# A change to a kernel

A Trainium2 kernel in raw Bass. Each change is traced through the code before it is run; then its result is given, and at the end why.

## The inputs

From the reference program:

~~~python
kernel_name = 'mk_decoder_postln_d1_seqx_r4_2c579a'
~~~

The reference program's inputs, by name, type and shape:

~~~text
x: float32 [8, 512, 256]
ctx_1024: float32 [8, 1024, 256]
L0_attn_Wq: float32 [1024, 256]
L0_attn_Wk: float32 [1024, 256]
L0_attn_Wv: float32 [256, 256]
L0_attn_Wdl: float32 [192, 256]
L0_attn_Wdt: float32 [16, 256]
L0_attn_Wout: float32 [256, 256]
L0_attn_A_log: float32 [16]
L0_attn_dt_bias: float32 [16]
L0_attn_Lp: float32 [16, 12]
L0_attn_ln_g: float32 [256]
L0_attn_ln_b: float32 [256]
L0_xattn_Wq: float32 [256, 256]
L0_xattn_Wk: float32 [256, 256]
L0_xattn_Wv: float32 [256, 256]
L0_xattn_Wo: float32 [256, 256]
L0_xattn_bo: float32 [256]
L0_ffn_gate_w: float32 [32, 256]
L0_ffn_gate_b: float32 [32]
L0_ffn_w1: float32 [32, 257, 1024]
L0_ffn_w2: float32 [32, 1025, 256]
~~~

## The kernel

This version passes the check below. Parts that the changes do not touch are left out, as marked.

~~~python
from contextlib import ExitStack
import numpy as np
import concourse.bass as bass
from concourse import mybir
F32 = mybir.dt.float32
BF16 = mybir.dt.bfloat16
ALU = mybir.AluOpType
ACT = mybir.ActivationFunctionType
AX_X = mybir.AxisListType.X
P = 128
B, T, D = 8, 512, 256
H, S, HD = 16, 64, 16
LV = 12
KV = 1024
# ... lines 15 to 33 left out
def jobs(names):
    return {n: k for k, n in enumerate(names)}
# ... lines 36 to 61 left out
def prologue(nc, sh, dram):
    with ExitStack() as ctx:
# ... lines 64 to 87 left out
        def _(sp):
# ... lines 89 to 101 left out
        def _(pool):
# ... lines 103 to 112 left out
        def _(pe):
# ... lines 114 to 129 left out
        def _(dve):
# ... lines 131 to 158 left out
        def _(act):
# ... lines 160 to 171 left out
        last = nc.vector.bn_aggr(mv[:, g, :], stats[:, g, :])
    return last
SECTIONS = ("pro", "first", "mid", "last", "tail")
class Lane:
    def __init__(self, lists, slots):
# ... lines 177 to 179 left out
        self.per_batch = n["mid"]
        assert self.per_batch % slots == 0
        self.start = {"pro": 0, "first": n["pro"], "mid": n["pro"] + n["first"]}
        self.start["last"] = self.start["mid"] + (B - 2) * n["mid"]
# ... lines 184 to 187 left out
    def count(self, sec, b, name):
        return self.latest(sec, b, (name, 0))
    def latest(self, sec, b, *needs):
        k = self.start[sec] + 1 + max(self.position(sec, name) + added for name, added in needs if name is not None)
        return k + (b - 1) * self.per_batch if sec == "mid" else k
    def position(self, sec, name):
        if name[0] == "before":
            return self.index["mid"][name[1:]] - self.per_batch
        return self.index[sec][name]
def sections(eng, body):
    body("pro", 0)
    body("first", 0)
    with eng.Fori(1, B - 1) as b:
        body("mid", b)
    body("last", B - 1)
    body("tail", B)
def flags(sec):
    return sec not in ("pro", "tail"), sec in ("mid", "last", "tail"), sec in ("first", "mid")
def sa_pair(sec, i, lag):
    now, prev, _ = flags(sec)
    p = i - lag
    return (p if now else None) if p >= 0 else (p + PAIRS if prev else None)
def sa_jobs(section):
    now, prev, nxt = flags(section)
# ... lines 212 to 214 left out
    for i in range(PAIRS if now else 5):
# ... lines 216 to 220 left out
        if i == 2 and nxt:
# ... lines 222 to 235 left out
def self_attention(nc, sh, dram):
    with ExitStack() as ctx:
# ... lines 238 to 279 left out
        act_full, act_evac = sem("sa_act_full"), sem("sa_act_evac")
        dve_full, dve_evac = sem("sa_dve_full"), sem("sa_dve_evac")
# ... lines 282 to 290 left out
        def _(sp):
# ... lines 292 to 300 left out
            def body(sec, b):
                now, prev, nxt = flags(sec)
                if now and nxt:
                    sp.wait_ge(act_full, SA_ACT.count(sec, b, ("qk", 0)))
                    sp.dma_start(xtv[:], x_of(b + 1)).then_inc(xv_loaded, 16)
                    sp.wait_ge(act_full, SA_ACT.count(sec, b, ("qk", PAIRS - 1)))
# ... lines 307 to 310 left out
        def _(pe):
            def body(sec, b):
                now, prev, nxt = flags(sec)
                def before(i, name):
                    return (name, i - 1) if i else ("before", name, PAIRS - 1)
                def take_a(name, after=None):
                    pe.wait_ge(act_evac, SA_ACT.latest(sec, b, (name, 0), (after, ACT_SLOTS)))
                    return psA[:, SA_ACT.slot(sec, name)]
                def take_v(name):
                    pe.wait_ge(dve_evac, SA_DVE.count(sec, b, name))
                    return psV[:, SA_DVE.slot(sec, name)]
                def evacuated_a(name):
                    pe.wait_ge(act_evac, SA_ACT.latest(sec, b, (name, ACT_SLOTS)))
# ... lines 324 to 346 left out
                for i in range(PAIRS if now else 5):
                    p = sa_pair(sec, i, 0)
                    if p is not None:
# ... lines 350 to 352 left out
                        for n, w in enumerate((wq, wk)):
# ... lines 354 to 365 left out
                    if p is not None:
                        out = take_a(("state", i), after=before(i, "ktok"))
                        pe.wait_ge(vp_ready, b * PAIRS + (i - 2 + 1))
                        for g, (s0, n) in enumerate(((0, 8), (4, 4), (8, 4), (12, 3))):
# ... lines 370 to 391 left out
                    if p is not None:
                        out = take_v(("far", i))
                        evacuated_a(("state", i))
                        for g, (s0, n) in enumerate(((0, 3), (3, 4), (7, 4), (11, 5))):
# ... lines 396 to 409 left out
                    if i == 2 and nxt:
# ... lines 411 to 427 left out
        def _(act):
            def body(sec, b):
                now, prev, nxt = flags(sec)
                bn = b + 1 if now else 0
                def full(name):
                    act.wait_ge(act_full, SA_ACT.count(sec, b, name))
                    return psA[:, SA_ACT.slot(sec, name)]
                def evacuate_values():
                    if now:
                        act.wait_ge(v_copied, b + 1)
                    for n in range(2):
                        src = full(("vl", n))
                        nc.scalar.copy(VL[:, 2 * n:2 * n + 2, :], src.rearrange("p (g c) -> p g c", c=BANK)[:, :, 0:NV]
                                       ).then_inc(act_evac, 1)
# ... lines 442 to 459 left out
                if sec == "pro":
                    act.nop().then_inc(act_evac, ACT_SLOTS)
# ... lines 462 to 467 left out
                for i in range(PAIRS):
                    if now:
                        src = full(("qk", i))
# ... lines 471 to 474 left out
                        last.then_inc(act_evac, 1)
                    if i < (PAIRS if now else 6) and sa_pair(sec, i, 2) is not None:
                        src = full(("state", i))[:, 0:512].rearrange("q (s c) -> q s c", c=32)
# ... lines 478 to 481 left out
                        last.then_inc(act_evac, 1)
                    if sa_pair(sec, i, 1) is not None:
                        nc.scalar.copy(Kt[:], full(("ktok", i))[:, 0:T]).then_inc(act_evac, 1)
                    if sa_pair(sec, i, 2) is not None:
                        nc.scalar.copy(nearT[:].rearrange("q h t -> q (h t)"), full(("near", i))[:, 0:2 * P]
                                       ).then_inc(act_evac, 1)
                    if i == 5 and prev:
                        normalise(0)
                    if i == 2 and nxt:
                        evacuate_values()
                    if i == 2 and prev:
                        nc.scalar.copy(YT[:, 1, :], full(("yT", 1))[:, 0:T]).then_inc(act_evac, 1)
                    if i == 3 and nxt:
                        level_exponentials()
                    if i == 4 and nxt:
                        distances()
                    if i == 6 and nxt:
                        decays()
                    if i == 7 and now:
                        nc.scalar.copy(YT[:, 0, :], full(("yT", 0))[:, 0:T]).then_inc(act_evac, 1)
# ... lines 502 to 505 left out
        def _(pool):
# ... lines 507 to 509 left out
            for n, c in enumerate(coefficients):
# ... lines 511 to 517 left out
            def body(sec, b):
                now, prev, nxt = flags(sec)
# ... lines 520 to 524 left out
                def level_logits():
                    pool.wait_ge(act_evac, SA_ACT.count(sec, b, ("vl", 1)) + ACT_SLOTS)
# ... lines 527 to 566 left out
                def decay_factors():
                    decb = sh.dec[:, :, :, bass.ds(b * H, H)]
                    for n, (level, mask) in enumerate(((0, M6A), (0, M6B), (1, M7))):
# ... lines 570 to 574 left out
                def copy_values():
                    if prev:
                        pool.wait_ge(act_full, SA_ACT.count(sec, b, ("near", 1)))
# ... lines 578 to 596 left out
                for i in range(PAIRS):
# ... lines 598 to 605 left out
                    if i == 3 and nxt:
                        level_logits()
                        differences()
                    if i in POLY and nxt:
# ... lines 610 to 612 left out
        def _(dve):
# ... lines 614 to 616 left out
            def body(sec, b):
                now, prev, nxt = flags(sec)
                bn = b + 1 if now else 0
                def full(name):
                    dve.wait_ge(dve_full, SA_DVE.count(sec, b, name))
                    return psV[:, SA_DVE.slot(sec, name)]
# ... lines 623 to 657 left out
                def output_factors():
# ... lines 659 to 662 left out
                    for n, (level, mask) in enumerate(((0, U6A), (0, U6B), (1, U7))):
# ... lines 664 to 668 left out
                if sec == "pro":
                    dve.nop().then_inc(dve_evac, DVE_SLOTS)
# ... lines 671 to 676 left out
                for i in range(PAIRS):
                    p = sa_pair(sec, i, 3)
                    if p is not None:
                        yv = Y[:].rearrange("p g (h c) -> p h g c", c=HD)
                        near = full(("nearT", i))[:, 0:2 * P].rearrange("p (h g c) -> p h g c", h=2, c=BLK)
                        for hh in range(2):
                            last = nc.vector.tensor_tensor(yv[:, 2 * p + hh], yv[:, 2 * p + hh], near[:, hh, :, 0:HD], ALU.add)
                        last.then_inc(dve_evac, 1)
# ... lines 685 to 687 left out
                    if p is not None:
                        nc.vector.tensor_tensor(
                            Wn[:, p % 2], full(("score", i))[:, 0:2 * G * BLK].rearrange("p (g h s) -> p h g s", g=G, h=2),
                            NEAR[:, 2 * p:2 * p + 2], ALU.mult).then_inc(dve_evac, 1)
# ... lines 692 to 698 left out
                    if p is not None:
                        src = full(("far", i))
# ... lines 701 to 704 left out
                        ).then_inc(dve_evac, 1)
                        dve.drain()
                        yp = Y[:, :, 32 * p:32 * p + 32]
                        nc.vector.tensor_reduce(yp, tmp[:, :, 0:3, :].rearrange("p g s c -> p g c s"), AX_X, ALU.add)
# ... lines 709 to 717 left out
                    if i == 2 and nxt:
                        spread_sums()
                    if i in (3, 4) and prev:
                        for g in (2 * i - 6, 2 * i - 5):
                            src = full(("out", g))
                            nc.vector.tensor_tensor(o[:, g, :], src[:, 0:D], xb[:, g, :], ALU.add).then_inc(dve_evac, 1)
# ... lines 724 to 736 left out
                    if i == 7 and nxt:
# ... lines 738 to 748 left out
        names = [f"n{k}" for k in range(len(shape))]
        sizes = {n: v for n, v in zip(names[1:], shape[1:])}
        ap = ap.bitcast(BF16) if dt == BF16 else ap
        return ap if len(shape) == 1 else ap.rearrange(f"p ({' '.join(names)}) -> p {' '.join(names)}", **sizes)
def load_group_weights(sp, sh, dram, which, n, e0):
    dst = sh.w1[n][:] if which == 1 else sh.w2[n][:]
    dst = dst.rearrange("p (e c) -> p e c", e=EG)
    for j in range(EG):
        e = bass.ds(e0 + j, 1)
        if which == 1:
            src = dram["w1"][e, 0:D, :].rearrange("o (p k) n -> p (o k n)", k=KD)
        else:
            src = dram["w2"][e, 0:F, :].rearrange("o (p c) n -> p (o c n)", c=FC)
        sp.dma_start(dst[:, j, :], src).then_inc((sh.w1_loaded if which == 1 else sh.w2_loaded)[n], 16)
QUADS, KT = 4, KV // P
STEPS = QUADS * KT
LEAD = 12
TAIL_STEPS = 20
CA_SCALE = HD ** -0.5
ROWS = 6 * HD
Q_PARTS = (0, 0, 1, 0, 2, 1)
K_PARTS = (0, 1, 0, 2, 0, 1)
def max_step(pos):
    return [("m", pos, k) for k in range(4)], ([("nmT", pos // KT - 1)] if pos % KT == 0 and pos else [])
def ca_jobs(section):
    a, v = [], []
    if section == "pro":
        a = ["x1T", "q", ("k", 0), ("k", 1), ("v", 0)]
        for pos in range(LEAD):
            m, n = max_step(pos)
            v += m + n
        return a, v
    now, prev, nxt = section != "tail", section != "first", section in ("first", "mid")
    for s in range(STEPS if now else TAIL_STEPS):
        if now:
            a += [("s", s, 0), ("s", s, 1)]
            if s == 2:
                a.append(("v", 1))
        if prev:
            if s == 2:
                v.append(("otr", 3))
            if s == 4:
                a.append("oT")
            if s in (6, 7):
                v += [("wo", 2 * (s - 6)), ("wo", 2 * (s - 6) + 1)]
            if s == 12:
                a.append("x2T")
            v += {13: ["lg"], 17: ["p8T"], 18: ["mg"], 19: ["mT"]}.get(s, [])
        if now and s % KT == 2 and s > KT:
            v.append(("otr", s // KT - 1))
        if nxt:
            a += {5: ["x1T"], 7: [("k", 0)], 10: [("k", 1)], 13: ["q"], 20: [("v", 0)]}.get(s, [])
        if now:
            m, n = max_step(s + LEAD)
            if nxt or s + LEAD < STEPS:
                v += m
            if nxt or s + LEAD <= STEPS:
                v += n
    return a, v
CA_ACT = Lane({s: ca_jobs(s)[0] for s in SECTIONS}, 2)
CA_DVE = Lane({s: ca_jobs(s)[1] for s in SECTIONS}, 3)
def per_batch(sec, b, n, k):
    return b * n + k
def cross_attention(nc, sh, dram):
    with ExitStack() as ctx:
        def sb(name, shape, dt=F32):
            return ctx.enter_context(nc.sbuf_tensor(name, shape, dt))
        def sem(name):
            return ctx.enter_context(nc.semaphore(name))
        early, half, scores, values = Region(sh.w1[0]), Region(sh.w2[0]), Region(sh.w1[1]), Region(sh.w2[1])
        KP, QP = early.take(2, 3, KV, dt=BF16), early.take(2, 3, T, dt=BF16)
        R, cT, wq = early.take(KV), early.take(KD, KV), early.take(KD, D)
        Kst, Qst = zip(*((r.take(8, KV, dt=BF16), r.take(8, T, dt=BF16)) for r in (half, scores)))
        x1T, xs = half.take(KD, T), half.take(G, D)
        wk, wv = scores.take(KD, D), scores.take(KD, D)
        Vc = values.take(KT, H, BLK)
        Pr = values.take(4, 2 * T)
        wo, zero = sb("cwo", [P, KD, D]), sb("zero", [P, 1])
        gw = sb("gw", [P, KD, E])
        gb, bo = sb("gb", [E, 1]), sb("bo", [P, D])
        x2T, oT = sb("x2T", [P, KD, T]), sb("oT", [P, KD, T])
        mx = sb("mx", [P, 2, 16, 2])
        nm, nr = sb("nm", [P, 16]), sb("nr", [P, 16])
        NM = sb("NM", [P, 8, 16], BF16)
        nmT = sb("nmT", [48, P], BF16)
        OT = sb("OT", [P, T])
        rec = sb("rec", [P, G, 4])
        O = sb("O", [P, G, D])
        o2 = sb("o2", [P, G, D])
        stats, mv, rstd = sb("cstats", [P, G, 6]), sb("cmv", [P, G, 2]), sb("crstd", [P, G, 1])
# ... lines 839 to 844 left out
        psV = ctx.enter_context(nc.psum_tensor("cpsV", [P, 3, BANK], F32))
        acc = ctx.enter_context(nc.psum_tensor("cacc", [P, BANK], F32))
        qk_loaded, w_loaded, ctx_loaded, zeroed = sem("ca_wqk"), sem("ca_w"), sem("ca_ctx"), sem("ca_zeroed")
        act_full, act_evac = sem("ca_act_full"), sem("ca_act_evac")
        dve_full, dve_evac = sem("ca_dve_full"), sem("ca_dve_evac")
# ... lines 850 to 852 left out
        av_done, acc_evac, o_ready = sem("ca_av_done"), sem("ca_acc_evac"), sem("ca_o_ready")
# ... lines 854 to 856 left out
        def parts(eng, ops, n, count):
            eng.wait_ge(whole_ready, count)
            if n < 2:
                high, mid, low, r = KP[:, n, 0, :], KP[:, n, 1, :], KP[:, n, 2, :], R[:]
            else:
                high, mid, low = QP[:, :, 0, :], QP[:, :, 1, :], QP[:, :, 2, :]
# ... lines 863 to 868 left out
            ops.tensor_tensor(mid, r, zeros, ALU.add)
            eng.drain()
            ops.tensor_tensor(low, r, mid, ALU.subtract)
# ... lines 872 to 875 left out
        def _(sp):
# ... lines 877 to 888 left out
            def stack_max(b, q):
                sp.wait_ge(nmt_ready, b * QUADS + q + 1)
                sp.dma_start(Qst[q // 2][ROWS:ROWS + 3, 4 * (q % 2):4 * (q % 2) + 4, :].rearrange("p h t -> p (h t)"),
                             nmT[:]).then_inc(nm_stacked, 16)
            def body(sec, b):
                now, prev, nxt = flags(sec)
# ... lines 895 to 897 left out
                if now:
                    if prev:
                        sp.wait_ge(act_full, CA_ACT.count(sec, b, ("s", 0, 1)))
                    stack(b, 1)
                    if nxt:
                        sp.wait_ge(act_full, CA_ACT.count(sec, b, ("v", 1)))
                        sp.dma_start(cT[:], ctx_b(b + 1)).then_inc(ctx_loaded, 16)
                    else:
                        sp.wait_ge(stacked, b * 384 + 384)
                        sp.wait_ge(act_full, CA_ACT.count(sec, b, ("v", 1)))
# ... lines 908 to 910 left out
                    if not nxt:
                        sp.wait_ge(act_full, CA_ACT.count(sec, b, ("s", 16, 1)))
                        load_group_weights(sp, sh, dram, 2, 0, 0)
                    if nxt:
                        sp.wait_ge(act_full, CA_ACT.count(sec, b, ("s", 16, 1)))
# ... lines 916 to 919 left out
                if now:
                    stack_max(b, 3)
                    if nxt:
                        stack_max(b + 1, 0)
                    else:
                        sp.wait_ge(act_full, CA_ACT.count(sec, b, ("s", STEPS - 1, 1)))
                        load_group_weights(sp, sh, dram, 1, 1, EG)
                        sp.wait_ge(av_done, B * STEPS)
# ... lines 928 to 931 left out
        def _(pe):
            def body(sec, b):
                now, prev, nxt = flags(sec)
                def take_a(name, after=None):
                    pe.wait_ge(act_evac, CA_ACT.latest(sec, b, (name, 0), (after, 2)))
                    return psA[:, CA_ACT.slot(sec, name)]
                def take_v(name, after=None):
                    pe.wait_ge(dve_evac, CA_DVE.latest(sec, b, (name, 0), (after, 3)))
                    return psV[:, CA_DVE.slot(sec, name)]
                def evacuated_a(name):
                    pe.wait_ge(act_evac, CA_ACT.count(sec, b, name) + 2)
# ... lines 943 to 954 left out
                                                    cT[:, k, n * BANK:(n + 1) * BANK], start=(k == 0), stop=(k == KD - 1))
                    last.then_inc(act_full, 1)
                def project_q():
                    out = take_a("q", after="x1T")
                    for hk in range(2):
                        for k in range(KD):
                            last = nc.tensor.matmul(out[:, hk * T:(hk + 1) * T], wq[:, k, hk * P:(hk + 1) * P], x1T[:, k, :],
                                                    start=(k == 0), stop=(k == KD - 1))
                    last.then_inc(act_full, 1)
                def project_v(hv):
                    out = take_a(("v", hv))
                    for c in range(KT):
                        for k in range(KD):
                            last = nc.tensor.matmul(out[:, c * P:(c + 1) * P], cT[:, k, c * P:(c + 1) * P],
                                                    wv[:, k, hv * P:(hv + 1) * P], start=(k == 0), stop=(k == KD - 1))
                    last.then_inc(act_full, 1)
                def max_scores(pos, *ks):
                    q = pos // KT % QUADS
                    if pos % KT == 0 and q % 2 == 0 and 0 in ks:
                        pe.wait_ge(stacked, ((b + pos // STEPS) * 2 + q // 2 + 1) * 192)
                    for k in ks:
                        out = take_v(max_step(pos)[0][k])
                        hh = 4 * (q % 2) + pos % KT // 2
                        g, half = 2 * (pos % 2) + k // 2, k % 2
                        nc.tensor.matmul(out, Qst[q // 2][0:ROWS, hh, g * P:(g + 1) * P],
                                         Kst[q // 2][0:ROWS, hh, half * BANK:(half + 1) * BANK],
                                         start=True, stop=True).then_inc(dve_full, 1)
                def max_transpose(pos):
                    for name in max_step(pos)[1]:
                        done = (pos // KT - 1)
                        pe.wait_ge(nm_ready, b * QUADS + done + 1)
# ... lines 986 to 1005 stand in the diff
                    if sec == "last":
                        return CA_ACT.start["last"] - CA_ACT.per_batch + CA_ACT.index["mid"][("v", 0)] + 1 + 2
                    back = len(CA_ACT.index["mid"]) - CA_ACT.index["mid"][("v", 0)]
                    return CA_ACT.start["mid"] + (b - 1) * CA_ACT.per_batch - back + 1 + 2
                def o_transposes(bb, q):
                    out = take_v(("otr", q))
                    pe.wait_ge(acc_evac, bb * QUADS + q + 2)
                    for g in range(G):
                        last = nc.tensor.transpose(out[:, g * P:(g + 1) * P], OT[:, g * P:(g + 1) * P], sh.ident[:])
                    last.then_inc(dve_full, 1)
                if sec == "pro":
                    transpose_x("x1T", sh.x[:, 0:G, :])
                    pe.wait_ge(qk_loaded, 16 * 2)
                    project_q()
                    pe.wait_ge(ctx_loaded, 16)
                    project_k(0)
                    project_k(1)
                    pe.wait_ge(w_loaded, 16 * 5)
                    project_v(0)
                    pe.wait_ge(zeroed, 4)
                    for pos in range(LEAD):
                        max_scores(pos, 0, 1, 2, 3)
                        max_transpose(pos)
# ... lines 1029 to 1034 stand in the diff
                        for pp in range(2):
                            out = take_a(("s", s, pp))
                            for n in range(2):
                                hh = 4 * (q % 2) + 2 * pp + n
                                last = nc.tensor.matmul(out[:, n * T:(n + 1) * T],
                                                        Kst[q // 2][0:ROWS + 3, hh, c * P:(c + 1) * P],
                                                        Qst[q // 2][0:ROWS + 3, hh, :], start=True, stop=True)
                            last.then_inc(act_full, 1)
                    if prev:
                        if s == 2:
                            o_transposes(b - 1, 3)
                        if s in (6, 7):
                            if s == 6:
                                evacuated_a("oT")
                            for g in (2 * (s - 6), 2 * (s - 6) + 1):
                                out = take_v(("wo", g))
                                for k in range(KD):
                                    last = nc.tensor.matmul(out[:, 0:D], oT[:, k, g * P:(g + 1) * P], wo[:, k, :],
                                                            start=(k == 0), stop=(k == KD - 1))
                                last.then_inc(dve_full, 1)
                        if s == 13:
                            out = take_v("lg")
                            evacuated_a("x2T")
                            for k in range(KD):
                                last = nc.tensor.matmul(out[0:E, :], gw[:, k, :], x2T[:, k, :],
                                                        start=(k == 0), stop=(k == KD - 1))
                            last.then_inc(dve_full, 1)
                        if s == 17:
                            pe.wait_ge(p8_ready, b)
                            out = take_v("p8T")
                            for g in range(G):
                                last = nc.tensor.transpose(out[:, g * P:(g + 1) * P], P8p[:, g * P:(g + 1) * P],
                                                           sh.ident[:])
                            last.then_inc(dve_full, 1)
                        if s == 18:
                            out = take_v("mg", after="p8T")
                            for g in range(G):
                                last = nc.tensor.matmul(out[0:E, 0:D], P8T[:, g, :], o2[:, g, :],
                                                        start=(g == 0), stop=(g == G - 1))
                            last.then_inc(dve_full, 1)
                        if s == 19:
                            out = take_v("mT", after="mg")
                            for k in range(KD):
                                last = nc.tensor.transpose(out[:, k * P:(k + 1) * P],
                                                           mgp[:].rearrange("e (p k) -> e k p", k=KD)[:, k, :], sh.ident[:])
# ... lines 1080 to 1088 stand in the diff
                        pe.wait_ge(o_ready, b * QUADS)
                        transpose_x("oT", O)
                    if prev and s == 12:
                        pe.wait_ge(x2_ready, b)
                        transpose_x("x2T", o2)
                    if nxt:
                        if s == 5:
                            pe.wait_ge(xs_ready, b + 1)
                            transpose_x("x1T", xs)
                        if s in (7, 10):
                            if s == 7:
                                pe.wait_ge(ctx_loaded, b * 16 + 32)
                            project_k(s // 10)
                        if s == 13:
# ... lines 1103 to 1122 stand in the diff
        @block.scalar
        def _(act):
            act.nop().then_inc(act_evac, 2)
            act.nop().then_inc(acc_evac, 1)
            def body(sec, b):
                now, prev, nxt = flags(sec)
                def full(name):
                    act.wait_ge(act_full, CA_ACT.count(sec, b, name))
                    return psA[:, CA_ACT.slot(sec, name)]
                def to_rows(name, dst):
                    nc.scalar.copy(dst[:].rearrange("p k t -> p (k t)"), full(name)).then_inc(act_evac, 1)
                def evac_whole(n, name):
                    src = full(name)
                    if sec != "pro":
                        act.wait_ge(parts_ready, (b + 1) * 3 + n)
                    elif n < 2:
                        act.wait_ge(parts_ready, n + 1)
                    nc.scalar.copy(R[:], src).then_inc(act_evac, 1)
                    act.drain().then_inc(whole_ready, 1)
                def evac_k(hk):
                    evac_whole(hk, ("k", hk))
                def evac_q():
                    evac_whole(2, "q")
                def evac_v(hv):
                    src = full(("v", hv)).rearrange("p (c h d) -> p c h d", c=KT, d=HD)
                    nc.scalar.copy(Vc[:, :, 8 * hv:8 * hv + 8, 0:HD], src).then_inc(act_evac, 1)
                if sec == "pro":
                    to_rows("x1T", x1T)
                    evac_q()
                    evac_k(0)
                    evac_k(1)
# ... lines 1154 to 1156 left out
                for s in range(STEPS if now else TAIL_STEPS):
                    if now:
                        for pp in range(2):
                            src = full(("s", s, pp))
                            if pp == 0 and (s >= 2 or prev):
                                act.wait_ge(av_done, per_batch(sec, b, STEPS, s - 1))
                            nc.scalar.activation(Pr[:, (2 * s + pp) % 4, :], src, ACT.Exp, scale=CA_SCALE
                                                 ).then_inc(act_evac, 1)
# ... lines 1165 to 1176 left out
                    if nxt:
# ... lines 1178 to 1185 left out
                    if s % KT == 0 and ((now and s) or (prev and s == 0)):
                        bb, q = (b, s // KT - 1) if s else (b - 1, 3)
                        act.wait_ge(av_done, (bb * QUADS + q + 1) * KT)
# ... lines 1189 to 1191 left out
        def _(pool):
# ... lines 1193 to 1195 left out
            nc.gpsimd.memset(Vc[:, :, :, HD:HD + 1], 1.0).then_inc(zeroed, 1)
            pool.drain()
            for k in Kst:
                nc.gpsimd.memset(k[ROWS:ROWS + 32], -1.0).then_inc(zeroed, 1)
            pool.drain()
            pool.wait_ge(zeroed, 4)
            def body(sec, b):
                now, prev, nxt = flags(sec)
                if nxt:
                    nc.gpsimd.tensor_tensor(xs[:], xb(b + 1), zero[:].unsqueeze(2).broadcast_to([P, G, D]), ALU.add
                                            ).then_inc(xs_ready, 1)
                if nxt:
                    pool.wait_ge(stacked, b * 384 + 384)
                    parts(pool, nc.gpsimd, 0, b * 3 + 4)
                if prev:
                    pool.wait_ge(var, b)
                    nc.gpsimd.tensor_tensor(rstd[:, :, 0], mv[:, :, 1], sh.eps[:, 0:G], ALU.add)
                    pool.drain()
                    nc.gpsimd.tensor_tensor(rstd[:, :, 0], rstd[:, :, 0], sh.mhalf[:, 0:G], ALU.pow).then_inc(rstd_ready, 1)
                if nxt:
                    for n in (1, 2):
                        parts(pool, nc.gpsimd, n, b * 3 + (n + 4))
            sections(pool, body)
        @block.vector
        def _(dve):
            dve.nop().then_inc(dve_evac, 3)
            dve.nop().then_inc(p8_saved, 16)
            nc.vector.memset(zero[:], 0.0)
            dve.drain().then_inc(zeroed, 1)
            def body(sec, b):
                now, prev, nxt = flags(sec)
                def full(name):
                    dve.wait_ge(dve_full, CA_DVE.count(sec, b, name))
                    return psV[:, CA_DVE.slot(sec, name)]
                def max_jobs(pos, with_scores=True):
                    m, n = max_step(pos)
                    q = pos // KT % QUADS
                    if with_scores:
                        for k, name in enumerate(m):
                            row = pos % KT // 2 * 4 + 2 * (pos % 2) + k // 2
                            nc.vector.tensor_reduce(mx[:, q % 2, row, k % 2:k % 2 + 1], full(name), AX_X, ALU.max
                                                    ).then_inc(dve_evac, 1)
                    if with_scores and pos % KT == KT - 1:
                        dve.drain()
                        nc.vector.tensor_reduce(nm[:], mx[:, q % 2], AX_X, ALU.max)
                        dve.drain()
                        nc.vector.tensor_copy(NM[:, 0], nm[:])
                        dve.drain()
                        nc.vector.tensor_tensor(nr[:], nm[:], NM[:, 0], ALU.subtract)
                        dve.drain()
                        nc.vector.tensor_copy(NM[:, 1], nr[:])
                        dve.drain()
                        nc.vector.tensor_tensor(NM[:, 2], nr[:], NM[:, 1], ALU.subtract).then_inc(nm_ready, 1)
                    for name in n:
                        src = full(name)
                        g_done = b * QUADS + pos // KT - 1
                        if not (sec == "pro"):
                            dve.wait_ge(nm_stacked, g_done * 16)
                        nc.vector.tensor_copy(nmT[:], src[0:48, 0:P // 2].bitcast(BF16))
                        dve.drain().then_inc(nmt_ready, 1)
                        dve.nop().then_inc(dve_evac, 1)
                def outputs(q):
                    src = full(("otr", q)).rearrange("p (g j c) -> p g j c", g=G, c=BLK)
                    nc.vector.reciprocal(rec[:], src[:, :, :, HD])
                    dve.drain()
                    ov = O[:].rearrange("p g (h c) -> p g h c", c=HD)
                    for g in range(G):
                        last = nc.vector.tensor_tensor(ov[:, g, 4 * q:4 * q + 4], src[:, g, :, 0:HD],
                                                       rec[:, g].unsqueeze(2).broadcast_to([P, 4, HD]), ALU.mult)
                    dve.drain().then_inc(o_ready, 1)
                    dve.nop().then_inc(dve_evac, 1)
                if sec == "pro":
                    for count, n in enumerate((2, 0, 1)):
                        parts(dve, nc.vector, n, count + 1)
                    dve.wait_ge(w_loaded, 16 * 5)
                    dve.wait_ge(zeroed, 4)
                    for pos in range(LEAD):
                        max_jobs(pos)
                    return
                for s in range(STEPS if now else TAIL_STEPS):
                    if prev:
                        if s == 2:
                            outputs(3)
                        if s in (6, 7):
                            for g in (2 * (s - 6), 2 * (s - 6) + 1):
                                nc.vector.tensor_tensor(o2[:, g, :], full(("wo", g))[:, 0:D], bo[:], ALU.add
                                                        ).then_inc(dve_evac, 1)
                        if s == 8:
                            dve.drain()
                            nc.vector.tensor_tensor(o2[:], o2[:], xb(b - 1), ALU.add)
                        if s == 9:
                            dve.drain()
                            layer_norm_stats(nc, dve, o2, stats, mv).then_inc(var, 1)
                        if s == 10:
                            dve.wait_ge(rstd_ready, b)
                            for g in range(G):
                                nc.vector.tensor_scalar(o2[:, g, :], o2[:, g, :], mv[:, g, 0:1], rstd[:, g, 0:1],
                                                        ALU.subtract, ALU.mult)
                            dve.drain().then_inc(x2_ready, 1)
                        if s == 11:
                            nc.vector.tensor_copy(xb(b - 1), o2[:])
                        if s == 13:
                            nc.vector.tensor_scalar(L[:], full("lg")[0:E, :], gb[:, 0:1], None, ALU.add
                                                    ).then_inc(dve_evac, 1)
                            dve.drain()
                            nc.vector.max(m8[:], L[:])
                            dve.drain()
                            nc.vector.tensor_scalar(nm8[:], m8[:, 0:1], -1.0, None, ALU.mult)
                            nc.vector.match_replace(L2[:], m8[:], L[:], -3.0e38)
                            dve.drain().then_inc(l_ready, 1)
                        if s == 16:
                            dve.wait_ge(e_ready, b)
                            dve.wait_ge(p8_saved, b * 16)
                            nc.vector.reciprocal(rsum[:], sume[:])
                            nc.vector.tensor_tensor(P8, L[:], L2[:], ALU.subtract)
                            dve.drain()
                            nc.vector.tensor_scalar(P8, P8, rsum[:, 0:1], None, ALU.mult).then_inc(p8_ready, 1)
                        if s == 17:
                            nc.vector.tensor_copy(P8T[:], full("p8T").rearrange("p (g e) -> p g e", g=G)[:, :, 0:E]
                                                  ).then_inc(dve_evac, 1)
                        if s == 18:
                            nc.vector.tensor_copy(mg, full("mg")[0:E, 0:D]).then_inc(dve_evac, 1)
                        if s == 19:
                            nc.vector.tensor_copy(sh.mT[:, :, :, bass.ds(b - 1, 1)].rearrange("p k e o -> p k (e o)"),
                                                  full("mT")[:, 0:KD * P].rearrange("p (k e) -> p k e", k=KD)[:, :, 0:E]
                                                  ).then_inc(dve_evac, 1)
                    if now and s % KT == 2 and s > KT:
                        outputs(s // KT - 1)
                    if now and (nxt or s + LEAD <= STEPS):
                        max_jobs(s + LEAD, nxt or s + LEAD < STEPS)
            sections(dve, body)
def experts(nc, sh, dram):
    with ExitStack() as ctx:
        def sb(name, shape, dt=F32):
            return ctx.enter_context(nc.sbuf_tensor(name, shape, dt))
        def sem(name):
            return ctx.enter_context(nc.semaphore(name))
        w1 = [t[:].rearrange("p (e k f) -> p e k f", e=EG, k=KD) for t in sh.w1]
        w2 = [t[:].rearrange("p (e c d) -> p e c d", e=EG, c=FC) for t in sh.w2]
        b1r, b1T = sb("b1r", [E, F]), sb("b1T", [P, FC, E])
        mg4 = [sb(f"mg4_{n}", [P, KD, EG, BLK]) for n in range(2)]
        hS, z, hT = sb("hS", [P, F]), sb("z", [P, FC, EG, B]), sb("hT", [P, FC, EG, BLK])
        og = [sb(f"og_{n}", [P, D]) for n in range(2)]
        psH = ctx.enter_context(nc.psum_tensor("psH", [P, 2 * BANK], F32))
        psT = ctx.enter_context(nc.psum_tensor("psHT", [P, FC, P], F32))
        psO = [ctx.enter_context(nc.psum_tensor(f"psO_{n}", [P, BANK], F32)) for n in range(2)]
        psB = ctx.enter_context(nc.psum_tensor("psB", [P, BANK], F32))
        b_loaded, b1_full, zeroed, mg_ready = sem("ex_b"), sem("ex_b1"), sem("ex_zeroed"), sem("ex_mg")
        h_full, h_evac, ht_full, z_ready, h_ready = (
            sem("ex_h_full"), sem("ex_h_evac"), sem("ex_ht_full"), sem("ex_z"), sem("ex_h_ready"))
        o_full, o_evac, o_saved = sem("ex_o_full"), sem("ex_o_evac"), sem("ex_o_saved")
        block = ctx.enter_context(nc.Block())
        @block.sync
        def _(sp):
            sp.dma_start(b1r[:], dram["w1"][:, D, :]).then_inc(b_loaded, 16)
            sp.dma_start(sh.b2[:], dram["w2"][:, F, :]).then_inc(sh.b2_loaded, 16)
            for n in range(2):
                sp.dma_start(sh.p8[n][:], sh.p8_dram[:, n * T:(n + 1) * T]).then_inc(sh.p8_loaded[n], 16)
            with sp.Fori(1, GROUPS // 2) as it:
                for n in range(2):
                    sp.wait_ge(h_full, it * 2 + n + 1)
                    load_group_weights(sp, sh, dram, 1, n, it * (2 * EG) + EG * n)
                    sp.wait_ge(o_full, it * 2 + n + 1)
                    load_group_weights(sp, sh, dram, 2, n, it * (2 * EG) + EG * n)
        @block.gpsimd
        def _(pool):
# ... lines 1362 to 1370 left out
        def _(pe):
# ... lines 1372 to 1406 left out
        def _(act):
# ... lines 1408 to 1424 left out
        def _(dve):
# ... lines 1426 to 1437 left out
def combine(nc, sh, dram, out):
    with ExitStack() as ctx:
# ... lines 1440 to 1452 left out
        full, summed, var, rstd_ready, y_ready = sem("co_full"), sem("co_summed"), sem("co_var"), sem("co_rstd"), sem("co_y")
# ... lines 1454 to 1456 left out
        def _(sp):
# ... lines 1458 to 1460 left out
            with sp.Fori(0, B // 2 - 1) as it:
                for n in range(2):
                    sp.wait_ge(full, it * 2 + n + 1)
                    sp.dma_start(p8[n][:], sh.p8_dram[:, bass.ds(it * (2 * T) + (2 + n) * T, T)]).then_inc(sh.p8_loaded[n], 16)
        @block.tensor
        def _(pe):
            pe.nop().then_inc(summed, 2)
            def batch(b, n, count):
                pe.wait_ge(sh.p8_loaded[n], count * 16 + 16)
                pe.wait_ge(summed, count * 2 + n + 1)
# ... lines 1471 to 1474 left out
                last.then_inc(full, 1)
# ... lines 1476 to 1483 left out
        def _(dve):
            dve.wait_ge(sh.b2_loaded, 16)
            for n, part in enumerate((oall[:, 0:2], oall[:, 2:B])):
# ... lines 1487 to 1489 left out
            with dve.Fori(0, B // 2) as it:
                for n in range(2):
                    dve.wait_ge(full, it * 2 + n + 1)
# ... lines 1493 to 1498 left out
        def _(pool):
# ... lines 1500 to 1511 left out
        def _(act):
# ... lines 1513 to 1527 left out
def decoder_layer(nc, dram, out):
    sh = Shared()
    with ExitStack() as ctx:
# ... lines 1531 to 1544 left out
        with ExitStack() as weights:
            sh.w1, sh.w2 = ([weights.enter_context(nc.sbuf_tensor(f"w{k}_{n}", [P, WCOLS], F32)) for n in range(2)]
# ... lines 1547 to 1584 left out
~~~

## The check

Each version is built for the chip and then run in the instruction-level simulator with its race detector on. The run must end, and the outputs must be finite and agree with the reference within bounds. A version can fail by a data race, a semaphore race, a deadlock, NaN or inf, wrong values, a read of memory that it has not written, or a refusal by the build. The simulator fills memory that was never written with NaN and refuses most reads of bytes that still belong to an earlier tile.

## Change 1, to the kernel above

~~~diff
--- before.py
+++ after.py
@@ -986,20 +986,19 @@
                         out = take_v(name)
                         nc.tensor.transpose(out[:, 0:P // 2].bitcast(BF16), NM[:].rearrange("p a b -> p (a b)"),
                                             sh.identb[:]).then_inc(dve_full, 1)
-                def values(bb, s, *heads):
+                def values(bb, s):
                     q, c = s // KT, s % KT
-                    if c == 0 and 0 in heads:
+                    if c == 0:
                         pe.wait_ge(acc_evac, bb * QUADS + q + 1)
                         if q == 0:
                             pe.wait_ge(act_evac, v0_evacuated(bb))
                         if q == 2:
                             evacuated_a(("v", 1))
-                    for jj in heads:
+                    for jj in range(4):
                         last = nc.tensor.matmul(acc[BLK * jj:BLK * (jj + 1), :], Vc[:, c, 4 * q + jj, :],
                                                 Pr[:, (2 * s + jj // 2) % 4, (jj % 2) * T:(jj % 2 + 1) * T],
                                                 start=(c == 0), stop=(c == KT - 1))
-                    if 3 in heads:
-                        last.then_inc(av_done, 1)
+                    last.then_inc(av_done, 1)
                 def v0_evacuated(bb):
                     if sec == "first":
                         return CA_ACT.count("pro", 0, ("v", 0)) + 2
@@ -1029,6 +1028,15 @@
                     return
                 for s in range(STEPS if now else TAIL_STEPS):
                     q, c = s // KT, s % KT
+                    maxima = now and (nxt or s + LEAD < STEPS)
+                    if now and s:
+                        pe.wait_ge(act_evac, CA_ACT.count(sec, b, ("s", s - 1, 1)) + 2)
+                        values(b, s - 1)
+                    elif prev and s == 0:
+                        pe.wait_ge(act_evac, CA_ACT.start[sec] + 2 + ((b - 1) * CA_ACT.per_batch if sec == "mid" else 0))
+                        values(b - 1, STEPS - 1)
+                    if maxima:
+                        max_scores(s + LEAD, 0, 1)
                     if now:
                         if c == 0:
                             pe.wait_ge(nm_stacked, (b * QUADS + q + 1) * 16)
@@ -1080,9 +1088,6 @@
                             last.then_inc(dve_full, 1)
                     if now and c == 2 and q:
                         o_transposes(b, q - 1)
-                    maxima = now and (nxt or s + LEAD < STEPS)
-                    if maxima:
-                        max_scores(s + LEAD, 0, 1)
                     if now and s == 2:
                         project_v(1)
                     if prev and s == 4:
@@ -1103,20 +1108,8 @@
                             project_q()
                         if s == 20:
                             project_v(0)
-                    if now and s:
-                        pe.wait_ge(act_evac, CA_ACT.count(sec, b, ("s", s - 1, 1)) + 2)
-                        values(b, s - 1, 0, 1)
-                    elif prev and s == 0:
-                        pe.wait_ge(act_evac, CA_ACT.start[sec] + 2 + ((b - 1) * CA_ACT.per_batch if sec == "mid" else 0))
-                        values(b - 1, STEPS - 1, 0, 1)
                     if maxima:
-                        max_scores(s + LEAD, 2)
-                    if now and s:
-                        values(b, s - 1, 2, 3)
-                    elif prev and s == 0:
-                        values(b - 1, STEPS - 1, 2, 3)
-                    if maxima:
-                        max_scores(s + LEAD, 3)
+                        max_scores(s + LEAD, 2, 3)
                     if now and (nxt or s + LEAD <= STEPS):
                         max_transpose(s + LEAD)
             sections(pe, body)
~~~

### Trace

1. The diff, hunk by hunk.
 - Hunk 1: `values(bb, s, *heads)` becomes `values(bb, s)`. It runs all four heads into `acc` from `Vc` and `Pr`, then increments `av_done` once.
 - Hunk 2: at the top of each step, `maxima` is computed. The `act_evac` wait with `values(b, s - 1)` (or `values(b - 1, STEPS - 1)`) comes first, then `max_scores(s + LEAD, 0, 1)`. All of this now precedes the scores of step s, `psA`.
 - Hunk 3: `max_scores(s + LEAD, 0, 1)` is removed from after `o_transposes(b, q - 1)`. The `psV` slots and `dve_full`/`dve_evac` are concerned.
 - Hunk 4: the split `values` calls and the single `max_scores` for 2 and 3 are removed. `max_scores(s + LEAD, 2, 3)` remains near the end, before `max_transpose`.

2. `values` merged. Heads 0 to 3 write `acc[BLK * jj:BLK * (jj + 1), :]`, with `start=(c == 0)` per head and a different output partition range per head, as before. The increment sits on head 3's matmul, the last issued. The Trainium skill's TensorE page says matmuls complete in program order, so `av_done` still covers all four heads. The guard `if c == 0` is met once per quad. This part closes.

3. Does `values(b, s - 1)` ahead of the scores of s deadlock? Its wait is `CA_ACT.count(sec, b, ("s", s - 1, 1)) + 2`, the evacuation of the second exp of step s-1. ACT's first exp of s-1 waits `av_done >= b*32 + s - 2`, which is `values(b, s-3)` and earlier; PE issued those in earlier steps. For s = 1: `values(b, 0)` needs exp 0, whose scores were issued at s = 0. For s = 9: `values(b, 8)` has c = 0, q = 1 and waits `acc_evac >= 2` in batch 0. ACT gives that in its step 8 after `av_done >= 8`, which `values(b, 7)`, issued at PE step 8, supplies. For s = 17 it also waits on `("v", 1)`, projected at s = 2. For s = 0 with prev, the wait is `CA_ACT.start[sec] + 2`, all jobs of the earlier section evacuated, whose last job is `("s", 31, 1)`, already issued. No cycle appears.

4. Do the early `max_scores` waits on `stacked` hang? At s = 4, pos = 16, q = 2: the wait is (0*2 + 1 + 1)*192 = 384, from `stack(b, 1)`, which in "first" waits on no score. At s = 20, pos = 32, q = 0: the wait is ((0 + 1)*2 + 0 + 1)*192 = 576. The printed SP wait for the next batch is on `("s", 16, 1)`, issued four PE steps earlier. The projections feeding it are at s = 7, 10 and 13. The SP lines after that wait are left out, but no printed line ties them to scores of step 20.

5. The `psV` lane next. `CA_DVE` gives each job a position from the list `v` of `ca_jobs`. In that list, per step, the `prev` jobs come first, then `if now and s % KT == 2 and s > KT: v.append(("otr", s // KT - 1))`, and only then `v += m`. The list is not touched. PE's order is: in a step that has one of those jobs, maxima 0 and 1 now issue before it. The question is whether the counts still name the right producer.

6. Numbers, section "first", b = 0. "pro" has LEAD = 12 positions of four maxima plus `("nmT", 0)` at pos 8: 49 jobs. Steps 0 to 9 of "first" cover pos 12 to 21: 40 maxima plus `("nmT", 1)` at pos 16, so 41 jobs. At s = 10 the list holds `("otr", 0)` as absolute job 90, then maxima 0 to 3 of pos 22 as jobs 91 to 94. Slots are three; the slot method itself is left out, but the assertion that `per_batch % slots == 0` and the three-job wait distance fit position mod 3. That puts `otr` in slot 0 and the maxima in slots 1, 2, 0, 1.

7. PE at s = 10, new order. Maximum 0 calls `take_v`, waiting `dve_evac >= 92`; maximum 1 waits for 93. With the initial 3 and jobs 0 to 89 evacuated, `dve_evac` reaches 93, so both go. They increment `dve_full` from 90 to 91 and then 92. Only later comes `o_transposes(b, 0)`: `take_v(("otr", q))` needs `dve_evac >= 91`, then `acc_evac >= 2`; four transposes write slot 0, and the last brings `dve_full` to 93.

8. DVE at s = 10 runs `outputs(0)` first. Its `full(("otr", 0))` is `dve.wait_ge(dve_full, CA_DVE.count(...))`, that is `dve_full >= 91`. The 91st increment is now maximum 0's matmul. DVE then issues `nc.vector.reciprocal(rec[:], src[:, :, :, HD])` and four `tensor_tensor` reads of slot 0, while the transposes into slot 0 are still ahead on PE.

9. Does anything else order those reads after the transposes? DVE has no other wait in `outputs`. Does anything order the transposes after the reads? `take_v` for `otr` demands only 91, satisfied by job 87's evacuation; `acc_evac` comes from ACT after `av_done >= 8`, unrelated to this DVE read. PE's first wait that needs the `otr` evacuation is maximum 2, `dve_evac >= 94`, issued after the transposes. So VectorE reads and TensorE writes of one PSUM slot are ordered neither way. The PSUM page of the Trainium skill adds that two engines on one bank and quadrant at once is a collision.

10. Is it a semaphore race instead? All `dve_full` increments come from PE in program order, so the 91st is always the same instruction. The wait has one definite meeter, only the wrong one.

11. Is it a hang at this point? DVE passes at 91, `dve_evac` goes to 94, and maximum 2 may proceed. DVE's wait for maximum 0 is 92 (met by maximum 1) and for maximum 1 is 93 (met by the transposes). Counts catch up at 94, so the step runs on.

12. Later places, briefly. The same swap recurs at s = 18 and 26, and with `prev` at s = 2 (`otr` 3), 6 and 7 (`wo`), 13, 17, 18 and 19. At s = 6, two `wo` jobs at p and p+1 precede maxima p+2 and p+3. Maximum 1 lands in slot p mod 3 before `wo` 0 writes that same slot, so the data is overwritten as well. Steps before 10 of "first" have only maxima and `nmT` in `v`, in unchanged order, so nothing is met earlier.

13. Forecast. The `values` move holds and no cycle was found. The maxima overtake jobs whose positions precede theirs, so `dve_full` releases DVE one job early. The first meeting is in "first" at s = 10, on every schedule: an unordered DVE read and PE write of `psV` slot 0. Stale, wrong `O` values would follow, but the race detector meets the access pair first.

Verdict before the run: it fails with a data race (chance of passing: 3 in 100).

### Result

The version failed with a data race.

~~~text
PsumBankConflict: PSUM bank conflict (core 0): DVE READ(cpsV) and the earlier PE WRITE(cpsV) both use PSUM bank 4, partitions 0-31, and nothing orders them: the earlier instruction is PE instruction #3160 and engine DVE is only synchronized with PE instructions through #3151.
Prior Instruction I-4182 :  PE Matmult out=[dt.float32@cpsV_set+384:[[1536, 128], [1, 128]]] in=[dt.float32@ident_set:[[128, 128], [1, 128]], dt.float32@OT_set+384:[[512, 128], [1, 128]]] start_tensor_calc=True stop_tensor_calc=True is_transpose=True tile_size=(128, 128) tile_position=(0, 0)  update:S[ca_dve_full]++1
Current Instruction I-7766 : DVE Reciprocal wait:S[ca_dve_full]>=91 out=[dt.float32@rec_set:[[16, 128], [1, 16]]] in=[dt.float32@cpsV_set+16:[[1536, 128], [32, 16]]] 
~~~

## Why change 1 failed

Another version passed the same check. Against the failing version:

~~~diff
--- before.py
+++ after.py
@@ -781,6 +781,9 @@
     now, prev, nxt = section != "tail", section != "first", section in ("first", "mid")
     for s in range(STEPS if now else TAIL_STEPS):
         if now:
+            m, n = max_step(s + LEAD)
+            if nxt or s + LEAD < STEPS:
+                v += m[:2]
             a += [("s", s, 0), ("s", s, 1)]
             if s == 2:
                 a.append(("v", 1))
@@ -799,9 +802,8 @@
         if nxt:
             a += {5: ["x1T"], 7: [("k", 0)], 10: [("k", 1)], 13: ["q"], 20: [("v", 0)]}.get(s, [])
         if now:
-            m, n = max_step(s + LEAD)
             if nxt or s + LEAD < STEPS:
-                v += m
+                v += m[2:]
             if nxt or s + LEAD <= STEPS:
                 v += n
     return a, v
@@ -1220,14 +1222,18 @@
                 def full(name):
                     dve.wait_ge(dve_full, CA_DVE.count(sec, b, name))
                     return psV[:, CA_DVE.slot(sec, name)]
-                def max_jobs(pos, with_scores=True):
-                    m, n = max_step(pos)
+                def row_maxima(pos, *ks):
+                    m, _ = max_step(pos)
+                    q = pos // KT % QUADS
+                    for k in ks:
+                        row = pos % KT // 2 * 4 + 2 * (pos % 2) + k // 2
+                        nc.vector.tensor_reduce(mx[:, q % 2, row, k % 2:k % 2 + 1], full(m[k]), AX_X, ALU.max
+                                                ).then_inc(dve_evac, 1)
+                def max_jobs(pos, *ks, with_scores=True):
+                    _, n = max_step(pos)
                     q = pos // KT % QUADS
                     if with_scores:
-                        for k, name in enumerate(m):
-                            row = pos % KT // 2 * 4 + 2 * (pos % 2) + k // 2
-                            nc.vector.tensor_reduce(mx[:, q % 2, row, k % 2:k % 2 + 1], full(name), AX_X, ALU.max
-                                                    ).then_inc(dve_evac, 1)
+                        row_maxima(pos, *ks)
                     if with_scores and pos % KT == KT - 1:
                         dve.drain()
                         nc.vector.tensor_reduce(nm[:], mx[:, q % 2], AX_X, ALU.max)
@@ -1263,9 +1269,11 @@
                     dve.wait_ge(w_loaded, 16 * 5)
                     dve.wait_ge(zeroed, 4)
                     for pos in range(LEAD):
-                        max_jobs(pos)
+                        max_jobs(pos, 0, 1, 2, 3)
                     return
                 for s in range(STEPS if now else TAIL_STEPS):
+                    if now and (nxt or s + LEAD < STEPS):
+                        row_maxima(s + LEAD, 0, 1)
                     if prev:
                         if s == 2:
                             outputs(3)
@@ -1315,7 +1323,7 @@
                     if now and s % KT == 2 and s > KT:
                         outputs(s // KT - 1)
                     if now and (nxt or s + LEAD <= STEPS):
-                        max_jobs(s + LEAD, nxt or s + LEAD < STEPS)
+                        max_jobs(s + LEAD, 2, 3, with_scores=nxt or s + LEAD < STEPS)
             sections(dve, body)
 def experts(nc, sh, dram):
     with ExitStack() as ctx:
~~~

`CA_DVE` numbers `psV` jobs by their order in `ca_jobs`. There `("otr", 0)` is listed at s = 10 of "first" before that step's maxima. "pro" gives 48 + 1 = 49 jobs and steps 0 to 9 give 40 + 1 = 41, so `otr` is job 90 and its count is 91, the printed `wait:S[ca_dve_full]>=91`.

The change issues `max_scores(s + LEAD, 0, 1)` ahead of `o_transposes(b, q - 1)`. Maximum 0 is therefore the 91st increment, maximum 1 the 92nd and the last transpose the 93rd. DVE's reciprocal is released by maximum 0 and reads slot 0 with nothing ordering it against the transposes. PE #3160 against #3151 fits: maximum 1, four score matmuls and four transposes make nine instructions. Code and message decide it: the n-th `dve_full` increment must come from the n-th listed job.

In the passing kernel the maxima stood after `o_transposes`, as the list had them.

The repair puts `v += m[:2]` at the head of each step and `v += m[2:]` later, and DVE runs `row_maxima(s + LEAD, 0, 1)` first. List, PE and DVE agree again, which is a cure.

A chip (not run) would be harmed: the semaphore lets DVE read before the transposes, and the PSUM page says overlapping accesses to one bank and quadrant raise an error and corrupt reads.

The trace in hindsight. The forecast was right. Steps 6 to 9 decided it: job 90, count 91, and maximum 0 supplying the 91st increment all recount and match the message.

Step 13 is false in "releases DVE one job early": by step 7's own count the transposes reach 93, two increments after 91.

Step 12's overwrite at s = 6 follows from the code but is not run. The passing version lacks it, since maxima 0 and 1 now precede the `wo` jobs in list, PE and DVE alike.

Step 6 leaned on the left-out slot method; bank 4 and offset 16 bear out slot 0. Step 4 rested on left-out SP lines; the passing version keeps the same PE order, so its pass settles steps 3 and 4 for the simulator.

To carry over. When a change moves a producer on one engine in a kernel whose semaphore counts and slots come from a job list, check that the list, the producer's issue order and the consumer's order still agree job by job.
